# A change to a kernel

A Trainium2 kernel in raw Bass. Each change is traced through the code before it is run; then its result is given, and at the end why.

## The inputs

From the reference program:

~~~python
kernel_name = 'mk_cond_seq_d2_seqx_r2_9f001e'
~~~

The reference program's inputs, by name, type and shape:

~~~text
x: float32 [8, 512, 512]
cond_1024: float32 [8, 512]
mask_BxSxSx11_ik0: int32 [8, 512, 512, 11]
L0_cond_W_self: float32 [512, 1024]
L0_cond_b_self: float32 [512]
L0_cond_w_bias: float32 [11]
L0_cond_b_bias: float32 []
L0_cond_Wq: float32 [2, 512, 512]
L0_cond_bq: float32 [2, 512]
L0_cond_Wk: float32 [2, 512, 512]
L0_cond_bk: float32 [2, 512]
L0_cond_Wout: float32 [2, 16, 32, 512]
L0_cond_bout: float32 [2, 512]
L1_cond_ln_g: float32 [512]
L1_cond_ln_b: float32 [512]
L1_cond_Wg: float32 [512, 512]
L1_cond_bg: float32 [512]
L1_cond_Wb: float32 [512, 512]
L1_cond_bb: float32 [512]
L1_cond_Wqkv: float32 [1536, 512]
L1_cond_bqkv: float32 [1536]
L1_cond_Wp: float32 [512, 512]
L1_cond_bp: float32 [512]
L1_cond_W1: float32 [2048, 512]
L1_cond_b1: float32 [2048]
L1_cond_W2: float32 [512, 2048]
L1_cond_b2: float32 [512]
~~~

## The kernel

This version passes the check below. Parts that the changes do not touch are left out, as marked.

~~~python
from contextlib import ExitStack
import concourse.bass as bass
from concourse import mybir
F32 = mybir.dt.float32
F32R = mybir.dt.float32r
I32 = mybir.dt.int32
ALU = mybir.AluOpType
ACT = mybir.ActivationFunctionType
AX = mybir.AxisListType.X
P = 128
B, N, D = 8, 512, 512
H = 16
DH = D // H
L = 11
NK = 20
MP = 32
FC = D // P
NT = N // P
HC = P // DH
HK = H * NK
CK = HC * NK
NEG = -9000000000000000.0
EPS = 1e-5
ds = bass.ds
def sems(nc, ctx, names):
    return {n: ctx.enter_context(nc.semaphore(n)) for n in names.split()}
# ... lines 27 to 30 left out
def prologue(nc, t, d):
    with ExitStack() as ctx:
        def sb(name, shape, dt=F32):
            return ctx.enter_context(nc.sbuf_tensor(name, shape, dt))
# ... lines 35 to 48 left out
        ones64 = sb("ones64", [P, 64])
# ... lines 50 to 55 left out
        bank = ctx.enter_context(nc.psum_tensor("p_bank", [P, 8, 512], F32))
# ... lines 57 to 62 left out
        def _(sp):
            sp.wait_ge(s["zeroed"], 1)
            sp.dma_start(cond64[:, :, :], d["cond64"]).then_inc(s["cond_in"], 16)
            sp.dma_start(wself_raw[:, :, :], d["wself_t"].rearrange("(c p) o -> p c o", p=P)).then_inc(s["ld_wself"], 16)
            for c in range(FC):
                sp.dma_start(x20[:, c, :].rearrange("p (b m) -> p b m", b=B)[:, :, 0:NK],
                             d["x_t"][:, :, c, 0:NK].rearrange("b p m -> p b m")).then_inc(s["ld_x20"], 16)
            sp.dma_start(hot20[:, :], d["hot20"]).then_inc(s["ld_hot"], 16)
            sp.dma_start(wk[:, :, :, :], d["wk_t"].rearrange("e (c p) o -> p e c o", p=P)).then_inc(s["ld_wk"], 16)
            sp.dma_start(wq[:, :, :, :], d["wq"].rearrange("e (c p) o -> p e c o", p=P)).then_inc(s["ld_wq"], 16)
            sp.dma_start(wout[:, :, :, :], d["wout_t"].rearrange("e (c p) o -> p e c o", p=P)).then_inc(s["ld_wout"], 16)
            sp.dma_start(wg[:, :, :], d["wg_t"].rearrange("(c p) o -> p c o", p=P)).then_inc(s["ld_gb"], 16)
            sp.dma_start(wb[:, :, :], d["wb_t"].rearrange("(c p) o -> p c o", p=P)).then_inc(s["ld_gb"], 16)
            for e in range(2):
                for g in range(2):
                    sp.wait_ge(s["v_done"], 2 * e + g + 1)
                    for part in range(2):
                        sp.dma_start(d["v_rows"][part, e, g * P:(g + 1) * P, :],
                                     vparts[:, g, part, :].bitcast(F32)).then_inc(s["st_v"], 16)
                for f in range(FC):
                    i = FC * e + f
                    sp.wait_ge(s["m_done_dve"], FC * (i + 1))
                    sp.wait_ge(s["m_done_act"], FC * (i + 1))
                    sp.dma_start(d["m_rows"][:, :, f, e, :].rearrange("b p k -> p b k"),
                                 mout[:, i % 2, :, :]).then_inc((s["st_m0"], s["st_m1"])[i % 2], 16)
            sp.wait_ge(s["gb_step"], 6)
            sp.dma_start(d["gb_rows"][:, 0, :], gs8[:, :]).then_inc(s["st_gb"], 16)
            sp.dma_start(d["gb_rows"][:, 1, :], bs8[:, :]).then_inc(s["st_gb"], 16)
            sp.wait_ge(s["st_gb"], 32)
            sp.wait_ge(s["st_v"], 16 * 8)
            sp.wait_ge(s["st_m0"], 16 * FC)
            sp.wait_ge(s["st_m1"], 16 * FC)
        @block.gpsimd
        def _(pool):
            nc.gpsimd.memset(x20[:, :, :], 0.0).then_inc(s["zeroed"], 1)
            nc.gpsimd.memset(ones64[:, :], 1.0).then_inc(s["zeroed"], 1)
            nc.gpsimd.memset(kdiag[:, :, :, :], 0.0).then_inc(s["zeroed"], 1)
            pool.wait_ge(s["w1_hi"], 1)
            nc.gpsimd.tensor_tensor(t["w1l"][:, :, :], wself_raw[:, 0:FC, :], t["w1h"][:, :, :].bitcast(F32),
                                    ALU.subtract).then_inc(s["w1_split"], 1)
        @block.scalar
        def _(act):
            act.dma_start(bq64[:, :, :, :], d["bq64"]).then_inc(s["bq_in"], 16)
            act.dma_start(t["bself"][:, :], d["b_self"]).then_inc(s["ld_const"], 16)
            act.dma_start(bout2[:, :, :], d["bout"]).then_inc(s["ld_const"], 16)
            act.dma_start(t["ident"][:, :], d["ident"]).then_inc(s["ld_const"], 16)
            act.dma_start(t["hot"][:, :], d["hot"]).then_inc(s["ld_const"], 16)
            act.dma_start(t["wbias"][:, :], d["w_bias"].partition_broadcast(P)).then_inc(s["ld_const"], 16)
            act.dma_start(t["bbias"][:, :], d["b_bias"].partition_broadcast(P)).then_inc(s["ld_const"], 16)
            act.dma_start(bk[:, :, :], d["bk"]).then_inc(s["ld_small"], 16)
            for row, src in ((bg8, d["bg"]), (bb8, d["bb"]), (lng8, d["ln_g"]), (lnb8, d["ln_b"])):
                act.dma_start(row[:, :], src.partition_broadcast(B)).then_inc(s["ld_small"], 16)
            act.wait_ge(s["ld_const"], 16 * 6)
            for o in range(FC):
                act.wait_ge(s["sf_ready"], o + 1)
                nc.scalar.activation(sf20[:, o, :], bank[:, 4 + o, 0:B * MP], ACT.Identity,
                                     bias=t["bself"][:, o:o + 1]).then_inc(s["sf_done"], 1)
            for i in range(2 * FC):
                if i >= 2:
                    act.wait_ge((s["st_m0"], s["st_m1"])[i % 2], 16 * (i // 2))
                for h in range(FC):
                    act.wait_ge(s["m_ready"], 2 * (FC * i + h) + 2)
                    nc.scalar.activation(mout[:, i % 2, 4:8, h * CK:(h + 1) * CK],
                                         bank[:, 2 * (h % 2) + 1, 0:4 * CK].rearrange("p (b k) -> p b k", b=4),
                                         ACT.Copy).then_inc(s["m_done_act"], 1)
# ... lines 128 to 130 left out
            nc.vector.tensor_copy(t["sq"][:, :], bank[0:64, 0, :]).then_inc(s["sq_hi"], 1)
            dve.wait_ge(s["sq_hi"], 1)
            nc.vector.tensor_tensor(t["sq"][32:64, :], bank[32:64, 0, :], t["sq"][32:64, :].bitcast(F32),
                                    ALU.subtract).then_inc(s["sq_split"], 1)
# ... lines 135 to 210 left out
                nc.tensor.matmul(out, t["sq"][:, o * P:(o + 1) * P], z20[:, :], start=True, stop=False)
# ... lines 212 to 266 left out
def graph(nc, t, d):
    with ExitStack() as ctx:
        def sb(name, shape, dt=F32):
            return ctx.enter_context(nc.sbuf_tensor(name, shape, dt))
        xraw = sb("xraw", [P, FC, N])
        xh, xl = sb("xh", [P, FC, N], F32R), sb("xl", [P, FC, N], F32R)
        xn = sb("xn", [P, NT, D])
        adj = sb("adj", [P, NT * 2 * NK, L], I32)
        adjw = sb("adjw", [P, NT * 2 * NK, L])
        cnt, vb, mask, blocked, cadd = (sb(n, [P, NT, 2, NK]) for n in ("cnt", "vb", "mask", "blocked", "cadd"))
        m = sb("m", [P, FC, 2, HK])
        vdiag = sb("vdiag", [CK, 2, 2, FC, P], F32R)
        z = sb("z", [64, N], F32R)
        sf = sb("sf", [P, FC, N])
        ot = sb("ot", [P, FC, N])
        e = sb("e", [P, NT, 2, H, NK])
        mx, sm, rc = (sb(n, [P, NT, 2 * H]) for n in ("mx", "sm", "rc"))
        wth, wtl = sb("wth", [CK, 2, N], F32R), sb("wtl", [CK, 2, N], F32R)
        st = sb("st", [P, NT, 6])
        mv = sb("mv", [P, NT, 2])
        ve, rstd, mhalf = sb("ve", [P, NT]), sb("rstd", [P, NT]), sb("mhalf", [P, NT])
        ln = sb("ln", [P, NT, D])
        hout = sb("hout", [P, FC, N])
        gcol, bcol = sb("gcol", [P, FC, B]), sb("bcol", [P, FC, B])
        onesr = sb("onesr", [64, P], F32R)
        ones64 = sb("g_ones64", [P, 64])
        bank = ctx.enter_context(nc.psum_tensor("g_bank", [P, 8, 512], F32))
        s = sems(nc, ctx, "x_t_in x_in adj_in m_in v_in gb_in set_up xh_done xl_done rs_ready z_done sf_ready "
                          "sf_done adj_step sc_ready mult_done add_done mx_done sub_done exp_done sum_done "
                          "rc_done w_done wtr_ready wh_done wl_done att_mm att_done back_ready h_done "
                          "st_done mv_done ve_done rstd_done ln_done lnt_ready lnt_done h_stored t_stored")
        block = ctx.enter_context(nc.Block())
        def heads(x):
            return x.unsqueeze(2).broadcast_to([P, 2, H, NK])
        def keys(x):
            return x.unsqueeze(2).broadcast_to([P, 2 * H, NK])
        @block.sync
        def _(sp):
# ... lines 305 to 309 left out
            def load_first(b):
                sp.dma_start(xraw[:, :, :], d["x_t"][ds(b, 1)].rearrange("o p c n -> (o p) c n")).then_inc(s["x_t_in"], 16)
            def load_adj(b):
                sp.dma_start(adj[:, :, :], d["adj"][ds(b, 1)].rearrange("o p k l -> (o p) k l")).then_inc(s["adj_in"], 16)
            def load_m(b):
                sp.dma_start(m[:, :, :, :], d["m_rows"][ds(b, 1)].rearrange("o p c e k -> (o p) c e k")).then_inc(s["m_in"], 16)
            def load_v(b):
                for part in range(2):
                    for dr in range(2):
                        for j in range(HC):
                            sp.dma_start(
                                vdiag[NK * j:NK * j + NK, part, dr, :, DH * j:DH * j + DH].bitcast(F32),
                                d["v_rows"][part, dr, ds(b * MP, NK), :].rearrange(
                                    "m (c j g) -> m c j g", c=FC, j=HC)[:, :, j, :]).then_inc(s["v_in"], 16)
            def load_x(b):
                sp.dma_start(xn[:, :, :], d["x"][ds(b, 1)].rearrange("o (t p) f -> (o p) t f", p=P)).then_inc(s["x_in"], 16)
            def stores(b, at):
                sp.wait_ge(s["h_done"], at[0])
                sp.dma_start(d["h_rows"][ds(b, 1)].rearrange("o p t f -> (o p) t f"), xn[:, :, :]).then_inc(s["h_stored"], 16)
                sp.wait_ge(s["lnt_done"], at[0])
                sp.dma_start(d["t_rows"][ds(b, 1)].rearrange("o p c n -> (o p) c n"), hout[:, :, :]).then_inc(s["t_stored"], 16)
            load_first(0)
            load_adj(0)
            load_m(0)
            load_v(0)
            load_x(0)
            def step(b):
                const = isinstance(b, int)
                four, one16, eight = (b * k if const else sp.snap(b * k) for k in (4, 16, 8))
                prev = b - 1 if const else sp.snap(b - 1)
                sp.wait_ge(s["rs_ready"], b)
                sp.wait_ge(s["xl_done"], b)
                load_first(b)
                sp.wait_ge(s["adj_step"], 6 * b)
                load_adj(b)
                sp.wait_ge(s["sc_ready"], four)
                load_m(b)
                sp.wait_ge(s["att_mm"], eight)
                load_v(b)
                stores(prev, (four,))
                sp.wait_ge(s["h_stored"], one16)
                sp.wait_ge(s["ln_done"], four)
                load_x(b)
            step(1)
            with sp.Fori(2, B) as b:
                step(b)
            stores(B - 1, (4 * B,))
            sp.wait_ge(s["h_stored"], 16 * B)
            sp.wait_ge(s["t_stored"], 16 * B)
        @block.gpsimd
        def _(pool):
            nc.gpsimd.memset(vdiag[:, :, :, :, :].bitcast(F32), 0.0).then_inc(s["set_up"], 1)
            nc.gpsimd.memset(onesr[:, :].bitcast(F32), 1.0).then_inc(s["set_up"], 1)
            nc.gpsimd.memset(ones64[:, :], 1.0).then_inc(s["set_up"], 1)
            nc.gpsimd.memset(mhalf[:, :], -0.5).then_inc(s["set_up"], 1)
            def front(b):
                pool.wait_ge(s["xh_done"], b + 1)
                pool.wait_ge(s["sf_ready"], 4 * b)
                nc.gpsimd.tensor_tensor(xl[:, :, :], xraw[:, :, :], xh[:, :, :].bitcast(F32),
                                        ALU.subtract).then_inc(s["xl_done"], 1)
            def softmax(b):
                for i in range(NT + 2):
                    if i < NT:
                        pool.wait_ge(s["mult_done"], 4 * b + i + 1)
                        nc.gpsimd.tensor_tensor(e[:, i], e[:, i], heads(cadd[:, i]), ALU.add).then_inc(s["add_done"], 1)
                    if i >= 2:
                        pool.wait_ge(s["rc_done"], 4 * b + i - 1)
                        pool.wait_ge(s["exp_done"], 4 * b + i - 1)
                        v = e[:, i - 2].rearrange("p e h k -> p (e h) k")
                        nc.gpsimd.tensor_tensor(v, v, keys(rc[:, i - 2]), ALU.mult).then_inc(s["w_done"], 1)
            def back(b):
                pool.wait_ge(s["ve_done"], 2 * b + 2)
                nc.gpsimd.tensor_tensor(rstd[:, :], ve[:, :], mhalf[:, :], ALU.pow).then_inc(s["rstd_done"], 1)
            pool.wait_ge(s["set_up"], 4)
            front(0)
            softmax(0)
            def step(b):
                front(b)
                back(b - 1)
                softmax(b)
            step(1)
            with pool.Fori(2, B) as b:
                step(b)
            back(B - 1)
        @block.scalar
        def _(act):
            act.wait_ge(s["gb_in"], 16 * 2 * FC)
            def self_features(b):
                for o in range(FC):
                    act.wait_ge(s["sf_ready"], 4 * b + o + 1)
                    act.wait_ge(s["att_done"], 4 * b)
                    nc.scalar.activation(sf[:, o, :], bank[:, (o + 1) % 2, :], ACT.Identity,
                                         bias=t["bself"][:, o:o + 1]).then_inc(s["sf_done"], 1)
            def exps(b):
                for i in range(NT):
                    act.wait_ge(s["sub_done"], 4 * b + i + 1)
                    nc.scalar.activation(e[:, i], e[:, i], ACT.Exp).then_inc(s["exp_done"], 1)
            def weights_t(b):
                for i in range(2 * FC):
                    act.wait_ge(s["wtr_ready"], 8 * b + i + 1)
                    act.wait_ge(s["att_mm"], 8 * b + max(i - 1, 0))
                    nc.scalar.activation(wth[:, i % 2, :], bank[0:CK, 6 + i % 2, :], ACT.Copy).then_inc(s["wh_done"], 1)
            def scale_ln(b, prev16):
                act.wait_ge(s["t_stored"], prev16)
                for f in range(FC):
                    act.wait_ge(s["lnt_ready"], 4 * b + f + 1)
                    nc.scalar.activation(hout[:, f, :], bank[:, 6 + f % 2, :], ACT.Identity,
                                         bias=bcol[:, f, ds(b, 1)], scale=gcol[:, f, ds(b, 1)]).then_inc(s["lnt_done"], 1)
            self_features(0)
            exps(0)
            def step(b):
                weights_t(b - 1)
                self_features(b)
                scale_ln(b - 1, 16 * b - 16)
                exps(b)
            step(1)
            with act.Fori(2, B) as b:
                step(b)
            weights_t(B - 1)
            scale_ln(B - 1, 16 * B - 16)
        @block.vector
        def _(dve):
            def front(b):
                dve.wait_ge(s["x_t_in"], 16 * b + 16)
                dve.wait_ge(s["sf_ready"], 4 * b)
                nc.vector.tensor_copy(xh[:, :, :], xraw[:, :, :]).then_inc(s["xh_done"], 1)
            def nonzero_rows(b):
                dve.wait_ge(s["rs_ready"], b + 1)
                dve.wait_ge(s["sf_ready"], 4 * b)
                nc.vector.tensor_scalar(z[:, :], bank[0:64, 0, :], 0.0, t["hot"][:, ds(b, 1)],
                                        ALU.not_equal, ALU.mult).then_inc(s["z_done"], 1)
            def labels(b):
                dve.wait_ge(s["adj_in"], 16 * b + 16)
                dve.wait_ge(s["w_done"], 4 * b)
                flat = "p t e k -> p (t e k)"
                wl = t["wbias"][:, :].unsqueeze(1).broadcast_to([P, NT * 2 * NK, L])
                nc.vector.tensor_tensor(adjw[:, :, :], adj[:, :, :], wl, ALU.mult).then_inc(s["adj_step"], 1)
                nc.vector.tensor_reduce(cnt[:].rearrange(flat), adj[:, :, :], AX, ALU.add).then_inc(s["adj_step"], 1)
                dve.wait_ge(s["adj_step"], 6 * b + 1)
                nc.vector.tensor_reduce(vb[:].rearrange(flat), adjw[:, :, :], AX, ALU.add).then_inc(s["adj_step"], 1)
                dve.wait_ge(s["adj_step"], 6 * b + 2)
                nc.vector.tensor_scalar(mask[:].rearrange(flat), cnt[:].rearrange(flat), 0.0, None,
                                        ALU.is_gt).then_inc(s["adj_step"], 1)
                nc.vector.tensor_scalar(blocked[:].rearrange(flat), cnt[:].rearrange(flat), 0.0, NEG,
                                        ALU.is_le, ALU.mult).then_inc(s["adj_step"], 1)
                dve.wait_ge(s["adj_step"], 6 * b + 5)
                nc.vector.scalar_tensor_tensor(cadd[:].rearrange(flat), vb[:].rearrange(flat), t["bbias"][:, 0:1],
                                               blocked[:].rearrange(flat), ALU.add, ALU.add).then_inc(s["adj_step"], 1)
            def softmax(b):
                dve.wait_ge(s["adj_step"], 6 * b + 6)
                dve.wait_ge(s["wtr_ready"], 8 * b)
                for i in range(NT + 2):
                    if i < NT:
                        dve.wait_ge(s["sc_ready"], 4 * b + i + 1)
                        sc = bank[:, 2 + 2 * (i % 2):4 + 2 * (i % 2), 0:HK].rearrange("p e (h k) -> p e h k", h=H)
                        nc.vector.tensor_tensor(e[:, i], sc, heads(mask[:, i]), ALU.mult).then_inc(s["mult_done"], 1)
                    if 1 <= i <= NT:
                        v = e[:, i - 1].rearrange("p e h k -> p (e h) k")
                        dve.wait_ge(s["add_done"], 4 * b + i)
                        nc.vector.tensor_reduce(mx[:, i - 1], v, AX, ALU.max).then_inc(s["mx_done"], 1)
                        dve.wait_ge(s["mx_done"], 4 * b + i)
                        nc.vector.tensor_tensor(v, v, keys(mx[:, i - 1]), ALU.subtract).then_inc(s["sub_done"], 1)
                    if i >= 2:
                        v = e[:, i - 2].rearrange("p e h k -> p (e h) k")
                        dve.wait_ge(s["exp_done"], 4 * b + i - 1)
                        nc.vector.tensor_reduce(sm[:, i - 2], v, AX, ALU.add).then_inc(s["sum_done"], 1)
                        dve.wait_ge(s["sum_done"], 4 * b + i - 1)
                        nc.vector.reciprocal(rc[:, i - 2], sm[:, i - 2]).then_inc(s["rc_done"], 1)
            def attention(b):
                dve.wait_ge(s["sf_done"], 4 * b + 4)
                dve.wait_ge(s["back_ready"], 4 * b)
                for i in range(2 * FC + 1):
                    if i < 2 * FC:
                        dve.wait_ge(s["wh_done"], 8 * b + i + 1)
                        nc.vector.tensor_tensor(wtl[:, i % 2, :], bank[0:CK, 6 + i % 2, :],
                                                wth[:, i % 2, :].bitcast(F32), ALU.subtract).then_inc(s["wl_done"], 1)
                    if i >= 2 and i % 2 == 0:
                        c = i // 2 - 1
                        dve.wait_ge(s["att_mm"], 8 * b + 2 * c + 2)
                        nc.vector.scalar_tensor_tensor(ot[:, c, :], bank[:, (c + 1) % 2, :], t["boutc"][:, c:c + 1],
                                                       sf[:, c, :], ALU.add, ALU.add).then_inc(s["att_done"], 1)
            def residual_ln(b):
                dve.wait_ge(s["x_in"], 16 * b + 16)
                dve.wait_ge(s["lnt_ready"], 4 * b)
                for i in range(NT):
                    dve.wait_ge(s["back_ready"], 4 * b + i + 1)
                    nc.vector.scalar_tensor_tensor(xn[:, i, :], bank[:, 6 + i % 2, :], 0.0, xn[:, i, :],
                                                   ALU.max, ALU.add).then_inc(s["h_done"], 1)
                for i in range(NT):
                    dve.wait_ge(s["h_done"], 4 * b + i + 1)
                    if i:
                        dve.wait_ge(s["st_done"], 4 * b + i)
                    nc.vector.bn_stats(st[:, i, :], xn[:, i, :]).then_inc(s["st_done"], 1)
                    if i:
                        nc.vector.bn_aggr(mv[:, i - 1, :], st[:, i - 1, :]).then_inc(s["mv_done"], 1)
                dve.wait_ge(s["st_done"], 4 * b + NT)
                dve.wait_ge(s["mv_done"], 4 * b + NT - 1)
                nc.vector.tensor_scalar(ve[:, 0:NT - 1], mv[:, 0:NT - 1, 1], EPS, None, ALU.add).then_inc(s["ve_done"], 1)
                nc.vector.bn_aggr(mv[:, NT - 1, :], st[:, NT - 1, :]).then_inc(s["mv_done"], 1)
                dve.wait_ge(s["mv_done"], 4 * b + NT)
                nc.vector.tensor_scalar(ve[:, NT - 1:NT], mv[:, NT - 1:NT, 1], EPS, None, ALU.add).then_inc(s["ve_done"], 1)
                dve.wait_ge(s["rstd_done"], b + 1)
                for i in range(NT):
                    nc.vector.tensor_scalar(ln[:, i, :], xn[:, i, :], mv[:, i, 0:1], rstd[:, i:i + 1],
                                            ALU.subtract, ALU.mult).then_inc(s["ln_done"], 1)
            front(0)
            nonzero_rows(0)
            labels(0)
            softmax(0)
            def step(b):
                front(b)
                attention(b - 1)
                nonzero_rows(b)
                labels(b)
                residual_ln(b - 1)
                softmax(b)
            step(1)
            with dve.Fori(2, B) as b:
                step(b)
            attention(B - 1)
            residual_ln(B - 1)
        @block.tensor
        def _(pe):
            def self_features(b):
                pe.wait_ge(s["x_t_in"], 16 * b + 16)
                pe.wait_ge(s["att_done"], 4 * b)
                for f in range(FC):
                    last = nc.tensor.matmul(bank[0:64, 0, :], ones64[:, :], xraw[:, f, :],
                                            start=f == 0, stop=f == FC - 1)
                last.then_inc(s["rs_ready"], 1)
                pe.wait_ge(s["xh_done"], b + 1)
                pe.wait_ge(s["xl_done"], b + 1)
                for o in range(FC):
                    if o == 1:
                        pe.wait_ge(s["z_done"], b + 1)
                    if o >= 2:
                        pe.wait_ge(s["sf_done"], 4 * b + o - 1)
                    out, col = bank[:, (o + 1) % 2, :], slice(o * P, (o + 1) * P)
                    for f in range(FC):
                        mm3(nc, out, t["w1h"][:, f, col], t["w1l"][:, f, col], xh[:, f, :], xl[:, f, :], f == 0, False)
                    if o == 0:
                        pe.wait_ge(s["z_done"], b + 1)
                    nc.tensor.matmul(out, t["sq"][:, col], z[:, :], start=False, stop=True).then_inc(s["sf_ready"], 1)
            def scores(b):
                pe.wait_ge(s["m_in"], 16 * b + 16)
                pe.wait_ge(s["sf_done"], 4 * b + 4)
                for i in range(NT):
                    pe.wait_ge(s["mult_done"], 4 * b + max(i - 1, 0))
                    for dr in range(2):
                        out = bank[:, 2 + 2 * (i % 2) + dr, 0:HK]
                        for f in range(FC):
                            nc.tensor.matmul(out, sf[:, f, i * P:(i + 1) * P], m[:, f, dr, :],
                                             start=f == 0, stop=False)
                        last = nc.tensor.matmul(out, onesr[:, :],
                                                t["bias_rows"][:, ds(b, 1), dr, :].rearrange("p o k -> p (o k)"),
                                                start=False, stop=True)
                    last.then_inc(s["sc_ready"], 1)
            def attention(b):
                pe.wait_ge(s["w_done"], 4 * b + 4)
                pe.wait_ge(s["v_in"], 16 * 16 * b + 16 * 16)
                pe.wait_ge(s["sf_done"], 4 * b + 4)
                pe.wait_ge(s["lnt_done"], 4 * b)
                for i in range(2 * FC + 1):
                    if i < 2 * FC:
                        c, dr = divmod(i, 2)
                        if i >= 2:
                            pe.wait_ge(s["wl_done"], 8 * b + i - 1)
                        for n in range(NT):
                            last = nc.tensor.transpose(
                                bank[0:CK, 6 + i % 2, n * P:(n + 1) * P],
                                e[:, n, dr, HC * c:HC * c + HC, :].rearrange("p h k -> p (h k)"), t["ident"][:, :])
                        last.then_inc(s["wtr_ready"], 1)
                    if i >= 1:
                        k = i - 1
                        c, dr = divmod(k, 2)
                        pe.wait_ge(s["wl_done"], 8 * b + k + 1)
                        if dr == 0 and c >= 2:
                            pe.wait_ge(s["att_done"], 4 * b + c - 1)
                        last = mm3(nc, bank[:, (c + 1) % 2, :], vdiag[:, 0, dr, c, :], vdiag[:, 1, dr, c, :],
                                   wth[:, k % 2, :], wtl[:, k % 2, :], dr == 0, dr == 1)
                        last.then_inc(s["att_mm"], 1)
            def back(b):
                pe.wait_ge(s["att_done"], 4 * b + 4)
                pe.wait_ge(s["wl_done"], 8 * b + 8)
                for i in range(NT):
                    if i >= 2:
                        pe.wait_ge(s["h_done"], 4 * b + i - 1)
                    for f in range(FC):
                        last = nc.tensor.transpose(bank[:, 6 + i % 2, f * P:(f + 1) * P],
                                                   ot[:, f, i * P:(i + 1) * P], t["ident"][:, :])
                    last.then_inc(s["back_ready"], 1)
            def ln_t(b):
                pe.wait_ge(s["ln_done"], 4 * b + 4)
                pe.wait_ge(s["h_done"], 4 * b + 4)
                for f in range(FC):
                    if f >= 2:
                        pe.wait_ge(s["lnt_done"], 4 * b + f - 1)
                    for i in range(NT):
                        last = nc.tensor.transpose(bank[:, 6 + f % 2, i * P:(i + 1) * P],
                                                   ln[:, i, f * P:(f + 1) * P], t["ident"][:, :])
                    last.then_inc(s["lnt_ready"], 1)
            pe.wait_ge(s["set_up"], 4)
            self_features(0)
            scores(0)
            def step(b):
                attention(b - 1)
                self_features(b)
                back(b - 1)
                ln_t(b - 1)
                scores(b)
            step(1)
            with pe.Fori(2, B) as b:
                step(b)
            attention(B - 1)
            back(B - 1)
            ln_t(B - 1)
def split_weights(nc, t, d):
    with ExitStack() as ctx:
        raw = ctx.enter_context(nc.sbuf_tensor("w_raw", [P, 4, FC, D], F32))
# ... lines 629 to 634 left out
        def _(sp):
            for k in range(4):
                src = d["wqkv_t"][:, k, :] if k < 3 else d["wp_t"]
                sp.dma_start(raw[:, k], src.rearrange("(c p) o -> p c o", p=P)).then_inc(w_in[k], 16)
        @block.vector
        def _(dve):
            for k in range(4):
                dve.wait_ge(w_in[k], 16)
                nc.vector.tensor_copy(dst[k][0], raw[:, k]).then_inc(s["w_hi"], 1)
                dve.wait_ge(s["w_hi"], k + 1)
                nc.vector.tensor_tensor(dst[k][1], raw[:, k], dst[k][0].bitcast(F32), ALU.subtract).then_inc(s["w_lo"], 1)
def attention(nc, t, d):
    with ExitStack() as ctx:
        def sb(name, shape, dt=F32):
            return ctx.enter_context(nc.sbuf_tensor(name, shape, dt))
# ... lines 650 to 653 left out
        sq, sk = sb("sq_stack", [P, 2, HC, N], F32R), sb("sk_stack", [P, 2, HC, N], F32R)
# ... lines 655 to 662 left out
        ln = sb("ln2", [P, NT, D])
# ... lines 664 to 666 left out
        st, mv = sb("st2", [P, NT, 6]), sb("mv2", [P, NT, 2])
        ve, rstd, mhalf = sb("ve2", [P, NT]), sb("rstd2", [P, NT]), sb("mhalf2", [P, NT])
        bank = ctx.enter_context(nc.psum_tensor("a_bank", [P, 8, 512], F32))
        O, DEN = 4, 5
# ... lines 671 to 675 left out
        STK = 16 * 24
# ... lines 677 to 765 left out
                nc.gpsimd.tensor_tensor(rstd[:, :], ve[:, :], mhalf[:, :], ALU.pow).then_inc(s["rstd_done"], 1)
# ... lines 767 to 784 left out
        def _(act):
            act.wait_ge(s["ld_c"], 64)
            def project(b, c):
                g = 4 * b + c
                if not (isinstance(b, int) and g == 0):
                    prev = (b, c - 1) if c else (b - 1, FC - 1)
                    act.wait_ge(stk[prev[1] % 2], STK * (use(*prev) + 1))
                act.wait_ge(s["q_ready"], g + 1)
                nc.scalar.activation(qh[:, :], bank[:, 6, :], ACT.Identity, bias=bqc[:, c:c + 1]).then_inc(s["qh_done"], 1)
                act.wait_ge(s["k_ready"], g + 1)
                nc.scalar.activation(kh[:, :], bank[:, 7, :], ACT.Identity, bias=bkc[:, c:c + 1]).then_inc(s["kh_done"], 1)
            def shift_rows(b, c):
                g = 4 * b + c
                if not (isinstance(b, int) and g == 0):
                    prev = (b, c - 1) if c else (b - 1, FC - 1)
                    act.wait_ge(shf[prev[1] % 2], 32 * (use(*prev) + 1))
                act.wait_ge(s["sh_ready"], g + 1)
                nc.scalar.activation(shrow[:, :], bank[0:2 * HC, 2, :], ACT.Copy).then_inc(s["shrow_done"], 1)
            def exps(b, c):
                g = 4 * b + c
                for i in range(8):
                    if not (isinstance(b, int) and 8 * g + i - 3 <= 0):
                        act.wait_ge(s["pv_done"], 8 * g + i - 3)
                    for k in range(2):
                        act.wait_ge(s["et_ready"], 16 * g + 2 * i + k + 1)
                        nc.scalar.activation(pt[:, i % 4, k, :], bank[:, k, :], ACT.Exp).then_inc(s["exp_done"], 1)
            def batch(b, more):
                for c in range(FC):
                    shift_rows(b, c)
                    exps(b, c)
                    if c < 2 or more:
                        project(*ahead(b, c, 2))
            project(0, 0)
            project(0, 1)
            batch(0, True)
            with act.Fori(1, B - 1) as b:
                batch(b, True)
            batch(B - 1, False)
# ... lines 823 to 934 left out
        def _(pe):
# ... lines 936 to 959 left out
            def scores(b, c, i):
                g = 4 * b + c
                if i == 0:
                    pe.wait_ge(stk[c % 2], STK * (use(b, c) + 1))
                    pe.wait_ge(s["shrow_done"], g)
                if i < 2:
                    pe.wait_ge(s["emax_done"], 16 * g)
                else:
                    pe.wait_ge(s["emax_done"], 16 * g + i - 1)
                j, n = divmod(i, NT)
                nc.tensor.matmul(bank[:, 2 + i % 2, :], sq[0:3 * DH, c % 2, j, n * P:(n + 1) * P],
                                 sk[0:3 * DH, c % 2, j, :], start=True, stop=True).then_inc(s["e_ready"], 1)
# ... lines 972 to 1021 left out
            E_AT = [0, 3, 3, 3, 3, 2, 2, 0]
# ... lines 1023 to 1051 left out
def program(nc, d):
    d["gb_rows"] = nc.dram_tensor("gb_rows", [B, 2, D], F32, kind="Internal").ap()
    d["v_rows"] = nc.dram_tensor("v_rows", [2, 2, B * MP, D], F32, kind="Internal").ap()
    d["m_rows"] = nc.dram_tensor("m_rows", [B, P, FC, 2, HK], F32, kind="Internal").ap()
    d["h_rows"] = nc.dram_tensor("h_rows", [B, P, NT, D], F32, kind="Internal").ap()
    d["t_rows"] = nc.dram_tensor("t_rows", [B, P, FC, N], F32, kind="Internal").ap()
    t = {}
    with ExitStack() as outer:
        t["ident"] = outer.enter_context(nc.sbuf_tensor("ident", [P, P], F32))
        with ExitStack() as ctx:
            def sb(name, shape, dt=F32):
                return ctx.enter_context(nc.sbuf_tensor(name, shape, dt))
            t["w1h"], t["w1l"] = sb("w1h", [P, FC, D], F32R), sb("w1l", [P, FC, D], F32R)
            t["sq"] = sb("sq", [64, D], F32R)
            t["hot"] = sb("hot", [64, B])
            t["bself"], t["boutc"] = sb("bself", [P, FC]), sb("boutc", [P, FC])
            t["wbias"], t["bbias"] = sb("wbias", [P, L]), sb("bbias", [P, 1])
# ... lines 1069 to 1071 left out
        with ExitStack() as ctx:
            def wt(name, width):
                return ctx.enter_context(nc.sbuf_tensor(name, [P, FC, width], F32R))
# ... lines 1075 to 1078 left out
def kernel(**inputs):
# ... lines 1080 to 1088 left out
    adj = a["mask_BxSxSx11_ik0"]
# ... lines 1090 to 1100 left out
    hot = np.zeros((64, B), np.float32)
    for b in range(B):
        hot[b, b] = hot[32 + b, b] = 1.0
# ... lines 1104 to 1133 left out
    for name, v in arrays.items():
        v = np.ascontiguousarray(v)
        feed["in_" + name] = v
        drams[name] = nc.dram_tensor("in_" + name, v.shape, mb.dt.from_np(v.dtype), kind="ExternalInput").ap()
    d = dict(drams)
    d["out"] = nc.dram_tensor("out_y", (B, N, D), mb.dt.float32, kind="ExternalOutput").ap()
# ... lines 1140 to 1143 left out
~~~

## The check

Each version is built for the chip and then run in the instruction-level simulator with its race detector on. The run must end, and the outputs must be finite and agree with the reference within bounds. A version can fail by a data race, a semaphore race, a deadlock, NaN or inf, wrong values, a read of memory that it has not written, or a refusal by the build. The simulator fills memory that was never written with NaN and refuses most reads of bytes that still belong to an earlier tile. The race detector takes semaphore waits and drains, with what follows from them, as order. Queue order serves between TensorE's matmuls and transposes, except in the row-tile case below; on another engine it does not order a compute instruction's write after an earlier compute instruction's read, whatever the distance. It also counts as data races, when nothing orders them, two engines on one PSUM bank and 32-partition quadrant, reads included; two matmuls from different row tiles of one tiling mode into one bank and quadrant; and two Pool instructions in which different Q7 cores both read or both write the same 16 partitions, the cores being counted from each operand's start partition. A wait on an engine's compute instruction covers its earlier compute instructions. Most reads of SBUF or PSUM bytes last written under another tensor's name are refused, padding included.

## Change 1, to the kernel above

~~~diff
--- before.py
+++ after.py
@@ -277,25 +277,33 @@
         m = sb("m", [P, FC, 2, HK])
         vdiag = sb("vdiag", [CK, 2, 2, FC, P], F32R)
         z = sb("z", [64, N], F32R)
-        sf = sb("sf", [P, FC, N])
+        sf2 = sb("sf", [P, 2, FC, N])
         ot = sb("ot", [P, FC, N])
         e = sb("e", [P, NT, 2, H, NK])
         mx, sm, rc = (sb(n, [P, NT, 2 * H]) for n in ("mx", "sm", "rc"))
         wth, wtl = sb("wth", [CK, 2, N], F32R), sb("wtl", [CK, 2, N], F32R)
         st = sb("st", [P, NT, 6])
         mv = sb("mv", [P, NT, 2])
-        ve, rstd, mhalf = sb("ve", [P, NT]), sb("rstd", [P, NT]), sb("mhalf", [P, NT])
+        ve, rstd, nmr, mhalf = (sb(n, [P, NT]) for n in ("ve", "rstd", "nmr", "mhalf"))
         ln = sb("ln", [P, NT, D])
         hout = sb("hout", [P, FC, N])
         gcol, bcol = sb("gcol", [P, FC, B]), sb("bcol", [P, FC, B])
         onesr = sb("onesr", [64, P], F32R)
         ones64 = sb("g_ones64", [P, 64])
         bank = ctx.enter_context(nc.psum_tensor("g_bank", [P, 8, 512], F32))
-        s = sems(nc, ctx, "x_t_in x_in adj_in m_in v_in gb_in set_up xh_done xl_done rs_ready z_done sf_ready "
+        SFB = (0, 6, 7, 1)
+        s = sems(nc, ctx, "x_t_in x_in adj_in m_in v_in gb_in set_up xh_done xl_done rs_ready z_done adjw_done nmr_done sf_ready "
                           "sf_done adj_step sc_ready mult_done add_done mx_done sub_done exp_done sum_done "
                           "rc_done w_done wtr_ready wh_done wl_done att_mm att_done back_ready h_done "
                           "st_done mv_done ve_done rstd_done ln_done lnt_ready lnt_done h_stored t_stored")
         block = ctx.enter_context(nc.Block())
+        def steps(eng, step):
+            step(1, 1, False)
+            step(2, 0, False)
+            with eng.Fori(1, B // 2 - 1) as k:
+                step(2 * k + 1, 1, False)
+                step(2 * k + 2, 0, False)
+            step(B - 1, 1, True)
         def heads(x):
             return x.unsqueeze(2).broadcast_to([P, 2, H, NK])
         def keys(x):
@@ -323,37 +331,45 @@
                                     "m (c j g) -> m c j g", c=FC, j=HC)[:, :, j, :]).then_inc(s["v_in"], 16)
             def load_x(b):
                 sp.dma_start(xn[:, :, :], d["x"][ds(b, 1)].rearrange("o (t p) f -> (o p) t f", p=P)).then_inc(s["x_in"], 16)
-            def stores(b, at):
-                sp.wait_ge(s["h_done"], at[0])
+            def store_h(b, four):
+                sp.wait_ge(s["h_done"], four)
                 sp.dma_start(d["h_rows"][ds(b, 1)].rearrange("o p t f -> (o p) t f"), xn[:, :, :]).then_inc(s["h_stored"], 16)
-                sp.wait_ge(s["lnt_done"], at[0])
+            def store_t(b, four):
+                sp.wait_ge(s["lnt_done"], four)
                 sp.dma_start(d["t_rows"][ds(b, 1)].rearrange("o p c n -> (o p) c n"), hout[:, :, :]).then_inc(s["t_stored"], 16)
+            def step(b, par, last):
+                if not last:
+                    sp.wait_ge(s["rs_ready"], b + 1)
+                    load_first(b + 1)
+                    sp.wait_ge(s["adj_step"], 5 * b + 5)
+                    load_adj(b + 1)
+                if not (isinstance(b, int) and b == 1):
+                    store_t(b - 2, 4 * b - 4)
+                sp.wait_ge(s["att_mm"], 8 * b)
+                load_v(b)
+                store_h(b - 1, 4 * b)
+                sp.wait_ge(s["h_stored"], 16 * b)
+                sp.wait_ge(s["ln_done"], 4 * b)
+                load_x(b)
+                if not last:
+                    sp.wait_ge(s["sc_ready"], 4 * b + 4)
+                    load_m(b + 1)
             load_first(0)
             load_adj(0)
             load_m(0)
             load_v(0)
             load_x(0)
-            def step(b):
-                const = isinstance(b, int)
-                four, one16, eight = (b * k if const else sp.snap(b * k) for k in (4, 16, 8))
-                prev = b - 1 if const else sp.snap(b - 1)
-                sp.wait_ge(s["rs_ready"], b)
-                sp.wait_ge(s["xl_done"], b)
-                load_first(b)
-                sp.wait_ge(s["adj_step"], 6 * b)
-                load_adj(b)
-                sp.wait_ge(s["sc_ready"], four)
-                load_m(b)
-                sp.wait_ge(s["att_mm"], eight)
-                load_v(b)
-                stores(prev, (four,))
-                sp.wait_ge(s["h_stored"], one16)
-                sp.wait_ge(s["ln_done"], four)
-                load_x(b)
-            step(1)
-            with sp.Fori(2, B) as b:
-                step(b)
-            stores(B - 1, (4 * B,))
+            sp.wait_ge(s["xl_done"], 1)
+            sp.wait_ge(s["rs_ready"], 1)
+            load_first(1)
+            sp.wait_ge(s["adj_step"], 5)
+            load_adj(1)
+            sp.wait_ge(s["sc_ready"], 4)
+            load_m(1)
+            steps(sp, step)
+            store_t(B - 2, 4 * B - 4)
+            store_h(B - 1, 4 * B)
+            store_t(B - 1, 4 * B)
             sp.wait_ge(s["h_stored"], 16 * B)
             sp.wait_ge(s["t_stored"], 16 * B)
         @block.gpsimd
@@ -367,6 +383,11 @@
                 pool.wait_ge(s["sf_ready"], 4 * b)
                 nc.gpsimd.tensor_tensor(xl[:, :, :], xraw[:, :, :], xh[:, :, :].bitcast(F32),
                                         ALU.subtract).then_inc(s["xl_done"], 1)
+            def label_products(b):
+                pool.wait_ge(s["adj_in"], 16 * b + 16)
+                pool.wait_ge(s["adj_step"], 5 * b)
+                nc.gpsimd.tensor_tensor(adjw[:, :, :], adj[:, :, :], t["wbias"][:, :].unsqueeze(1).broadcast_to(
+                    [P, NT * 2 * NK, L]), ALU.mult).then_inc(s["adjw_done"], 1)
             def softmax(b):
                 for i in range(NT + 2):
                     if i < NT:
@@ -380,26 +401,41 @@
             def back(b):
                 pool.wait_ge(s["ve_done"], 2 * b + 2)
                 nc.gpsimd.tensor_tensor(rstd[:, :], ve[:, :], mhalf[:, :], ALU.pow).then_inc(s["rstd_done"], 1)
+            def step(b, par, last):
+                if not last:
+                    front(b + 1)
+                back(b - 1)
+                softmax(b)
+                if not last:
+                    label_products(b + 1)
             pool.wait_ge(s["set_up"], 4)
             front(0)
+            label_products(0)
+            front(1)
             softmax(0)
-            def step(b):
-                front(b)
-                back(b - 1)
-                softmax(b)
-            step(1)
-            with pool.Fori(2, B) as b:
-                step(b)
+            label_products(1)
+            steps(pool, step)
             back(B - 1)
         @block.scalar
         def _(act):
             act.wait_ge(s["gb_in"], 16 * 2 * FC)
-            def self_features(b):
+            def front(b):
+                act.wait_ge(s["x_t_in"], 16 * b + 16)
+                act.wait_ge(s["sf_ready"], 4 * b)
+                nc.scalar.activation(xh[:, :, :], xraw[:, :, :], ACT.Copy).then_inc(s["xh_done"], 1)
+            def self_features(b, par):
+                act.wait_ge(s["att_done"], 4 * b - 4 if not isinstance(b, int) else max(4 * b - 4, 0))
                 for o in range(FC):
                     act.wait_ge(s["sf_ready"], 4 * b + o + 1)
-                    act.wait_ge(s["att_done"], 4 * b)
-                    nc.scalar.activation(sf[:, o, :], bank[:, (o + 1) % 2, :], ACT.Identity,
+                    nc.scalar.activation(sf2[:, par, o, :], bank[:, SFB[o], :], ACT.Identity,
                                          bias=t["bself"][:, o:o + 1]).then_inc(s["sf_done"], 1)
+            def normalise(b):
+                act.wait_ge(s["lnt_ready"], 4 * b)
+                act.wait_ge(s["rstd_done"], b + 1)
+                act.wait_ge(s["nmr_done"], b + 1)
+                for i in range(NT):
+                    nc.scalar.activation(ln[:, i, :], xn[:, i, :], ACT.Identity, bias=nmr[:, i:i + 1],
+                                         scale=rstd[:, i:i + 1]).then_inc(s["ln_done"], 1)
             def exps(b):
                 for i in range(NT):
                     act.wait_ge(s["sub_done"], 4 * b + i + 1)
@@ -415,48 +451,48 @@
                     act.wait_ge(s["lnt_ready"], 4 * b + f + 1)
                     nc.scalar.activation(hout[:, f, :], bank[:, 6 + f % 2, :], ACT.Identity,
                                          bias=bcol[:, f, ds(b, 1)], scale=gcol[:, f, ds(b, 1)]).then_inc(s["lnt_done"], 1)
-            self_features(0)
+            def step(b, par, last):
+                self_features(b, par)
+                if not (isinstance(b, int) and b == 1):
+                    scale_ln(b - 2, 16 * b - 32)
+                if not last:
+                    front(b + 1)
+                weights_t(b - 1)
+                normalise(b - 1)
+                exps(b)
+            front(0)
+            self_features(0, 0)
+            front(1)
             exps(0)
-            def step(b):
-                weights_t(b - 1)
-                self_features(b)
-                scale_ln(b - 1, 16 * b - 16)
-                exps(b)
-            step(1)
-            with act.Fori(2, B) as b:
-                step(b)
+            steps(act, step)
+            scale_ln(B - 2, 16 * B - 32)
             weights_t(B - 1)
+            normalise(B - 1)
             scale_ln(B - 1, 16 * B - 16)
         @block.vector
         def _(dve):
-            def front(b):
-                dve.wait_ge(s["x_t_in"], 16 * b + 16)
-                dve.wait_ge(s["sf_ready"], 4 * b)
-                nc.vector.tensor_copy(xh[:, :, :], xraw[:, :, :]).then_inc(s["xh_done"], 1)
             def nonzero_rows(b):
                 dve.wait_ge(s["rs_ready"], b + 1)
                 dve.wait_ge(s["sf_ready"], 4 * b)
-                nc.vector.tensor_scalar(z[:, :], bank[0:64, 0, :], 0.0, t["hot"][:, ds(b, 1)],
+                nc.vector.tensor_scalar(z[:, :], bank[0:64, 1, :], 0.0, t["hot"][:, ds(b, 1)],
                                         ALU.not_equal, ALU.mult).then_inc(s["z_done"], 1)
             def labels(b):
                 dve.wait_ge(s["adj_in"], 16 * b + 16)
                 dve.wait_ge(s["w_done"], 4 * b)
                 flat = "p t e k -> p (t e k)"
-                wl = t["wbias"][:, :].unsqueeze(1).broadcast_to([P, NT * 2 * NK, L])
-                nc.vector.tensor_tensor(adjw[:, :, :], adj[:, :, :], wl, ALU.mult).then_inc(s["adj_step"], 1)
                 nc.vector.tensor_reduce(cnt[:].rearrange(flat), adj[:, :, :], AX, ALU.add).then_inc(s["adj_step"], 1)
-                dve.wait_ge(s["adj_step"], 6 * b + 1)
+                dve.wait_ge(s["adjw_done"], b + 1)
                 nc.vector.tensor_reduce(vb[:].rearrange(flat), adjw[:, :, :], AX, ALU.add).then_inc(s["adj_step"], 1)
-                dve.wait_ge(s["adj_step"], 6 * b + 2)
+                dve.wait_ge(s["adj_step"], 5 * b + 1)
                 nc.vector.tensor_scalar(mask[:].rearrange(flat), cnt[:].rearrange(flat), 0.0, None,
                                         ALU.is_gt).then_inc(s["adj_step"], 1)
                 nc.vector.tensor_scalar(blocked[:].rearrange(flat), cnt[:].rearrange(flat), 0.0, NEG,
                                         ALU.is_le, ALU.mult).then_inc(s["adj_step"], 1)
-                dve.wait_ge(s["adj_step"], 6 * b + 5)
+                dve.wait_ge(s["adj_step"], 5 * b + 4)
                 nc.vector.scalar_tensor_tensor(cadd[:].rearrange(flat), vb[:].rearrange(flat), t["bbias"][:, 0:1],
                                                blocked[:].rearrange(flat), ALU.add, ALU.add).then_inc(s["adj_step"], 1)
             def softmax(b):
-                dve.wait_ge(s["adj_step"], 6 * b + 6)
+                dve.wait_ge(s["adj_step"], 5 * b + 5)
                 dve.wait_ge(s["wtr_ready"], 8 * b)
                 for i in range(NT + 2):
                     if i < NT:
@@ -475,7 +511,7 @@
                         nc.vector.tensor_reduce(sm[:, i - 2], v, AX, ALU.add).then_inc(s["sum_done"], 1)
                         dve.wait_ge(s["sum_done"], 4 * b + i - 1)
                         nc.vector.reciprocal(rc[:, i - 2], sm[:, i - 2]).then_inc(s["rc_done"], 1)
-            def attention(b):
+            def attention(b, par):
                 dve.wait_ge(s["sf_done"], 4 * b + 4)
                 dve.wait_ge(s["back_ready"], 4 * b)
                 for i in range(2 * FC + 1):
@@ -487,10 +523,9 @@
                         c = i // 2 - 1
                         dve.wait_ge(s["att_mm"], 8 * b + 2 * c + 2)
                         nc.vector.scalar_tensor_tensor(ot[:, c, :], bank[:, (c + 1) % 2, :], t["boutc"][:, c:c + 1],
-                                                       sf[:, c, :], ALU.add, ALU.add).then_inc(s["att_done"], 1)
+                                                       sf2[:, par, c, :], ALU.add, ALU.add).then_inc(s["att_done"], 1)
             def residual_ln(b):
                 dve.wait_ge(s["x_in"], 16 * b + 16)
-                dve.wait_ge(s["lnt_ready"], 4 * b)
                 for i in range(NT):
                     dve.wait_ge(s["back_ready"], 4 * b + i + 1)
                     nc.vector.scalar_tensor_tensor(xn[:, i, :], bank[:, 6 + i % 2, :], 0.0, xn[:, i, :],
@@ -509,48 +544,46 @@
                 dve.wait_ge(s["mv_done"], 4 * b + NT)
                 nc.vector.tensor_scalar(ve[:, NT - 1:NT], mv[:, NT - 1:NT, 1], EPS, None, ALU.add).then_inc(s["ve_done"], 1)
                 dve.wait_ge(s["rstd_done"], b + 1)
-                for i in range(NT):
-                    nc.vector.tensor_scalar(ln[:, i, :], xn[:, i, :], mv[:, i, 0:1], rstd[:, i:i + 1],
-                                            ALU.subtract, ALU.mult).then_inc(s["ln_done"], 1)
-            front(0)
+                nc.vector.scalar_tensor_tensor(nmr[:, :], mv[:, :, 0], -1.0, rstd[:, :],
+                                               ALU.mult, ALU.mult).then_inc(s["nmr_done"], 1)
+            def step(b, par, last):
+                attention(b - 1, 1 - par)
+                residual_ln(b - 1)
+                softmax(b)
+                if not last:
+                    nonzero_rows(b + 1)
+                    labels(b + 1)
             nonzero_rows(0)
             labels(0)
             softmax(0)
-            def step(b):
-                front(b)
-                attention(b - 1)
-                nonzero_rows(b)
-                labels(b)
-                residual_ln(b - 1)
-                softmax(b)
-            step(1)
-            with dve.Fori(2, B) as b:
-                step(b)
-            attention(B - 1)
+            nonzero_rows(1)
+            labels(1)
+            steps(dve, step)
+            attention(B - 1, 1)
             residual_ln(B - 1)
         @block.tensor
         def _(pe):
             def self_features(b):
                 pe.wait_ge(s["x_t_in"], 16 * b + 16)
-                pe.wait_ge(s["att_done"], 4 * b)
+                if not (isinstance(b, int) and b == 0):
+                    pe.wait_ge(s["att_done"], 4 * b - 4)
+                    pe.wait_ge(s["h_done"], 4 * b - 4)
                 for f in range(FC):
-                    last = nc.tensor.matmul(bank[0:64, 0, :], ones64[:, :], xraw[:, f, :],
+                    last = nc.tensor.matmul(bank[0:64, 1, :], ones64[:, :], xraw[:, f, :],
                                             start=f == 0, stop=f == FC - 1)
                 last.then_inc(s["rs_ready"], 1)
                 pe.wait_ge(s["xh_done"], b + 1)
                 pe.wait_ge(s["xl_done"], b + 1)
                 for o in range(FC):
-                    if o == 1:
+                    if o == FC - 1:
                         pe.wait_ge(s["z_done"], b + 1)
-                    if o >= 2:
-                        pe.wait_ge(s["sf_done"], 4 * b + o - 1)
-                    out, col = bank[:, (o + 1) % 2, :], slice(o * P, (o + 1) * P)
+                    out, col = bank[:, SFB[o], :], slice(o * P, (o + 1) * P)
                     for f in range(FC):
                         mm3(nc, out, t["w1h"][:, f, col], t["w1l"][:, f, col], xh[:, f, :], xl[:, f, :], f == 0, False)
-                    if o == 0:
-                        pe.wait_ge(s["z_done"], b + 1)
-                    nc.tensor.matmul(out, t["sq"][:, col], z[:, :], start=False, stop=True).then_inc(s["sf_ready"], 1)
-            def scores(b):
+                for o in range(FC):
+                    nc.tensor.matmul(bank[:, SFB[o], :], t["sq"][:, o * P:(o + 1) * P], z[:, :],
+                                     start=False, stop=True).then_inc(s["sf_ready"], 1)
+            def scores(b, par):
                 pe.wait_ge(s["m_in"], 16 * b + 16)
                 pe.wait_ge(s["sf_done"], 4 * b + 4)
                 for i in range(NT):
@@ -558,7 +591,7 @@
                     for dr in range(2):
                         out = bank[:, 2 + 2 * (i % 2) + dr, 0:HK]
                         for f in range(FC):
-                            nc.tensor.matmul(out, sf[:, f, i * P:(i + 1) * P], m[:, f, dr, :],
+                            nc.tensor.matmul(out, sf2[:, par, f, i * P:(i + 1) * P], m[:, f, dr, :],
                                              start=f == 0, stop=False)
                         last = nc.tensor.matmul(out, onesr[:, :],
                                                 t["bias_rows"][:, ds(b, 1), dr, :].rearrange("p o k -> p (o k)"),
@@ -567,7 +600,7 @@
             def attention(b):
                 pe.wait_ge(s["w_done"], 4 * b + 4)
                 pe.wait_ge(s["v_in"], 16 * 16 * b + 16 * 16)
-                pe.wait_ge(s["sf_done"], 4 * b + 4)
+                pe.wait_ge(s["sf_done"], (4 * b + 8) if not isinstance(b, int) else min(4 * b + 8, 4 * B))
                 pe.wait_ge(s["lnt_done"], 4 * b)
                 for i in range(2 * FC + 1):
                     if i < 2 * FC:
@@ -600,7 +633,7 @@
                     last.then_inc(s["back_ready"], 1)
             def ln_t(b):
                 pe.wait_ge(s["ln_done"], 4 * b + 4)
-                pe.wait_ge(s["h_done"], 4 * b + 4)
+                pe.wait_ge(s["sf_done"], (4 * b + 12) if not isinstance(b, int) else min(4 * b + 12, 4 * B))
                 for f in range(FC):
                     if f >= 2:
                         pe.wait_ge(s["lnt_done"], 4 * b + f - 1)
@@ -608,18 +641,18 @@
                         last = nc.tensor.transpose(bank[:, 6 + f % 2, i * P:(i + 1) * P],
                                                    ln[:, i, f * P:(f + 1) * P], t["ident"][:, :])
                     last.then_inc(s["lnt_ready"], 1)
+            def step(b, par, last):
+                self_features(b)
+                if not (isinstance(b, int) and b == 1):
+                    ln_t(b - 2)
+                attention(b - 1)
+                back(b - 1)
+                scores(b, par)
             pe.wait_ge(s["set_up"], 4)
             self_features(0)
-            scores(0)
-            def step(b):
-                attention(b - 1)
-                self_features(b)
-                back(b - 1)
-                ln_t(b - 1)
-                scores(b)
-            step(1)
-            with pe.Fori(2, B) as b:
-                step(b)
+            scores(0, 0)
+            steps(pe, step)
+            ln_t(B - 2)
             attention(B - 1)
             back(B - 1)
             ln_t(B - 1)
~~~

### Trace

**Step 1. Hunks in order.**
- Declarations: `sf` becomes `sf2` with two halves. `nmr`, `SFB = (0, 6, 7, 1)`, `adjw_done`, `nmr_done` and the `steps` helper are added.
- Sync: `stores` splits into `store_h` and `store_t`. Loads of batch b+1 move into step b. The waits on `rs_ready` and `adj_step` change, and the `xl_done` wait stays only before `load_first(1)`.
- Pool: `label_products` writes `adjw`, and `front` runs one batch ahead.
- Scalar: it gains `front` (`xh`) and `normalise` (`ln`), and `scale_ln` lags by two batches.
- Vector: it loses `front`, the `adjw` product and the `ln` pass. It reads row sums from bank 1 and adds `nmr`.
- Tensor: self features use banks 0, 6, 7, 1 and the z matmuls go last. The order becomes `self_features(b)`, `ln_t(b-2)`, `attention(b-1)`, `back(b-1)`, `scores(b, par)`.

**Step 2. Loop coverage.** `steps` runs b=1 and b=2, then `Fori(1, 3)` gives k=1 with b=3,4 and k=2 with b=5,6, then b=7. Every batch occurs once. Parity is 1 for odd b and 0 for even b. `attention(b - 1, 1 - par)` reads half 0 for batch 0 at b=1, half 1 for batch 1 at b=2, and `attention(B - 1, 1)` reads half 1 for batch 7. These match what was written.

**Step 3. Can `sf2[:, par]` be overwritten early?** At b=2 Scalar writes half 0. The readers of batch 0 are `scores(0)` on TensorE and the `ot` instructions on Vector. `att_done >= 4*2-4 = 4` covers the latter. `sf_ready >= 9` comes from a later TensorE instruction than `scores(0)`, which covers the former. At b=7 the values are 24 and 29, and the same argument holds. This one closes.

**Step 4. PSUM banks 0, 1, 6, 7.** `self_features(2)` waits for `att_done >= 4` and `h_done >= 4`, so batch 0's `ot` reads and the residual reads of banks 6/7 are over. `attention(0)` waited for `sf_done >= 8`, so the batch 1 feature reads are over. At b=3 the `lnt_done >= 4` wait in `attention(1)` covers `scale_ln(0)`. Within a batch, the Vector read of row sums in bank 1 is closed by `if o == FC - 1: pe.wait_ge(s["z_done"], b + 1)`, because `SFB[3]` is 1. Each feature group has its own bank, so opening the groups one after another and finishing them with z clears no other group's bits. The Trainium skill's PSUM page makes the zero region one bank by the written quadrants. The body of `mm3` is left out.

`ln_t(0)` in step 2 waits for `sf_done >= 12`, so batch 2's features have left banks 6 and 7 before the transposes arrive. For `ln_t(6)` the wait is `min(36, 32) = 32`, which is reachable.

**Step 5. Deadlock?** At b=1 TensorE runs `self_features(1)`, which needs `xh_done >= 2` and `xl_done >= 2`. Both come from `front(1)` in the Scalar and Pool preambles. `attention(0)` needs `sf_done >= 8`, the first work of Scalar's step 1. `normalise(0)` then needs `nmr_done >= 1`, and Vector supplies it in `residual_ln(0)` after Pool's `back(0)`. Pool reaches `back(0)` after `front(2)`, which needs `xh_done >= 3`. Scalar issues that before `weights_t(0)`, once `load_first(2)` has landed and `sf_ready >= 8`. At b=2 `scale_ln(0)` meets `ln_t(0)`, which precedes `attention(1)` on TensorE. At the end `ln_t(6)`, `attention(7)`, `back(7)`, `ln_t(7)` pair with `scale_ln(6)`, `weights_t(7)`, `normalise(7)`, `scale_ln(7)`. No cycle appears.

**Step 6. Labels.** `labels(b)` makes five increments: cnt, vb, mask, blocked, cadd. The constants 5b+1, 5b+4 and 5b+5 match. `adjw` is written by Pool, and `adjw_done >= b + 1` precedes its reduction. The rewrite for batch 1 waits for `adj_step >= 5`. `load_adj(1)` also waits for 5, which covers the `adj` readers on both engines, since vb waited for the product. This is clean.

**Step 7. `nmr`, `ln` and `xn`.** `nmr` is written after `rstd_done` and read after `nmr_done`. All `mv` entries precede `rstd` through `ve_done`. The next `nmr` write follows `x_in >= 16b+16`, and `load_x(b)` followed `ln_done >= 4b`, so Scalar's reads are over. `ln` is rewritten after `lnt_ready >= 4b`. All new Scalar operands lie in SBUF and are legal for it. The growth is about 8 KiB per partition, which is small.

**Step 8. Who protects `xraw` now?** For each batch `xraw` is read by the TensorE row sums, by Scalar's `xh` copy and by Pool's `xl` subtraction. The old sync step waited for both `rs_ready` and `xl_done`. The new step has only:
`sp.wait_ge(s["rs_ready"], b + 1)`
`load_first(b + 1)`

Does another chain imply `xl_done >= b + 1`? For b=2, sync has already waited for `sc_ready >= 8`. `scores(1)` waited on `mult_done` of batch 1, and Vector reached that after `rstd_done >= 1`. On Pool, `back(0)` follows `front(2)`, so a wait on it covers `xl` of batch 2. From b=2 on, that chain closes the question.

**Step 9. The same question at b=1.** Here `load_first(2)` overwrites batch 1's `xraw`. Sync has seen `xl_done >= 1`, `rs_ready >= 1`, `adj_step >= 5`, `sc_ready >= 4` and now `rs_ready >= 2`. Pool's order is `front(0)`, `label_products(0)`, `front(1)`, `softmax(0)`.

`rs_ready = 2` comes from the row sums at the head of `self_features(1)`. Before them TensorE waited for `x_t_in >= 32`, `att_done >= 0`, `h_done >= 0`, in `scores(0)` for `m_in >= 16`, `sf_done >= 4` and `mult_done` up to 2, and earlier for `set_up >= 4` and batch 0's `x_t_in`, `xh_done`, `xl_done` and `z_done`. The waits `xh_done >= 2` and `xl_done >= 2` stand after the row sums.

**Step 10. Could `mult_done = 2` carry Pool's `front(1)`?** Vector issues the multiplication for i=0, then the one for i=1 before its first `add_done` wait. Ahead of these stand `adj_step >= 5`, whose Pool input is `adjw_done >= 1`, and `wtr_ready >= 0`. `label_products(0)` precedes `front(1)` on Pool, so it proves nothing about it. Scalar's `sf_done = 4` likewise precedes its own `front(1)`.

Hence neither the `xh` copy nor the `xl` subtraction of batch 1 is ordered before the DMA of batch 2 into the same bytes. No semaphore path exists. `front(1)` on Pool even waits for Scalar's whole copy first, while the row sums are only four matmuls.

**Step 11. Forecast.** The waits and operands traced elsewhere hold. The unordered pair is `load_first(2)` writing `xraw` against batch 1's reads in Scalar's and Pool's `front(1)`. It lies early in the graph phase and is missing on every schedule, so a detector that counts semaphores as order should report it. Wrong values could follow only if the DMA lands early, and the race ranks ahead of that. The expectation is a data race.

Verdict before the run: it fails with a data race (chance of passing: 6 in 100).

### Result

The version was refused by the build.

~~~text
AssertionError: tensor_tensor on nc.gpsimd: mult with in0 dt.int32, in1 dt.float32 and out dt.float32 has no Pool-engine datapath: with a floating-point out the Pool engine runs only pow, or add, subtract and mult on floating-point inputs (neuron-cc: NCC_IBIR766 "the Pool engine only supports pow/add/subtract/mult for float TensorTensor", or NCC_IXCG966 / NCC_IXCG083 when in0 is a 32- or 64-bit integer); use nc.vector.tensor_tensor
  line 1104, in program: graph(nc, t, d)
  line 375, in graph: @block.gpsimd
  line 413, in _: label_products(0)
  line 389, in label_products: nc.gpsimd.tensor_tensor(adjw[:, :, :], adj[:, :, :], t["wbias"][:, :].unsqueeze(1).broadcast_to(
~~~

## Trying a fix

The build refuses `label_products(0)`: on `nc.gpsimd`, a `mult` with in0 `adj` (int32), in1 the broadcast `t["wbias"]` (float32) and out `adjw` (float32) has no Pool datapath. As the message puts it, a floating-point result there needs floating-point inputs, or `pow`. The original made this product in `nc.vector.tensor_tensor`; change 1 moved it to Pool. The other printed Pool `tensor_tensor` calls have float inputs. The product can run where mixed types are legal. Vector is proven by the original line, and a Pool cast would add a second pass and its own wait. `adjw_done` stays, now incremented by Vector. Behind the refusal stands the race of trace steps 9 and 10: `load_first(2)` overwrites `xraw` after `rs_ready >= 2` alone. It needs `xl_done >= b + 1`, which carries `xh_done >= b + 1` too.

~~~diff
--- before.py
+++ after.py
@@ -341,4 +341,5 @@
                 if not last:
                     sp.wait_ge(s["rs_ready"], b + 1)
+                    sp.wait_ge(s["xl_done"], b + 1)
                     load_first(b + 1)
                     sp.wait_ge(s["adj_step"], 5 * b + 5)
@@ -384,9 +385,4 @@
                 nc.gpsimd.tensor_tensor(xl[:, :, :], xraw[:, :, :], xh[:, :, :].bitcast(F32),
                                         ALU.subtract).then_inc(s["xl_done"], 1)
-            def label_products(b):
-                pool.wait_ge(s["adj_in"], 16 * b + 16)
-                pool.wait_ge(s["adj_step"], 5 * b)
-                nc.gpsimd.tensor_tensor(adjw[:, :, :], adj[:, :, :], t["wbias"][:, :].unsqueeze(1).broadcast_to(
-                    [P, NT * 2 * NK, L]), ALU.mult).then_inc(s["adjw_done"], 1)
             def softmax(b):
                 for i in range(NT + 2):
@@ -407,12 +403,8 @@
                 back(b - 1)
                 softmax(b)
-                if not last:
-                    label_products(b + 1)
             pool.wait_ge(s["set_up"], 4)
             front(0)
-            label_products(0)
             front(1)
             softmax(0)
-            label_products(1)
             steps(pool, step)
             back(B - 1)
@@ -481,4 +473,6 @@
                 dve.wait_ge(s["w_done"], 4 * b)
                 flat = "p t e k -> p (t e k)"
+                wl = t["wbias"][:, :].unsqueeze(1).broadcast_to([P, NT * 2 * NK, L])
+                nc.vector.tensor_tensor(adjw[:, :, :], adj[:, :, :], wl, ALU.mult).then_inc(s["adjw_done"], 1)
                 nc.vector.tensor_reduce(cnt[:].rearrange(flat), adj[:, :, :], AX, ALU.add).then_inc(s["adj_step"], 1)
                 dve.wait_ge(s["adjw_done"], b + 1)
~~~

The product returns to a form that built before; `adjw_done >= b + 1` still precedes the `vb` reduction, and `adj_step >= 5 * b` in the preceding `softmax` protects `adjw` from its rewrite. The added `xl_done` wait is met by `front(b)`, one Pool step earlier, so it closes no cycle. The build stopped before Scalar, Vector and TensorE were traced, so another refusal, such as over register expressions in the paired loop, or a race may still show. A pass is more likely than not. Chance of passing: 77 in 100.

The patched version passed the check.

The run confirms that the build accepts the product on Vector and that the check finds no race in the whole version; it was not run on a chip. No run tested the `xl_done` wait alone. The patch cures the fault, but gives up one part of the change: Pool no longer shares the label work with Vector. A float copy of `adj` made before the product could keep it on Pool.

## Why change 1 failed

The deciding rule is the message's: beside `pow`, Pool's `tensor_tensor` with a floating-point out does not take a 32- or 64-bit integer as in0. `adj` is declared `I32`, while `adjw` takes the default `F32`. Before the change the product was issued on Vector, so the Pool rule never applied to it.

The race of steps 9 and 10 was never run by itself. Its rule is that a DMA may overwrite `xraw` only after all three readers, and `rs_ready` speaks for the row sums alone. Before the change, sync also waited for `xl_done` before each `load_first` but that of batch 0.

On a chip. The build refuses this version, so no program exists and nothing reaches a chip.

The trace in hindsight. Step 6 went wrong. It followed `adjw_done` and the five `adj_step` increments, then closed with "This is clean". It did not ask whether a multiplication legal on Vector stays legal on Pool. Step 7 checked that the new Scalar operands were legal, but no step did so for the new Pool instruction.

Steps 9 and 10 recount correctly: none of sync's waits before `load_first(2)` carries `front(1)` of Scalar or Pool. The patched version closes it with `sp.wait_ge(s["xl_done"], b + 1)`: Pool's subtraction follows `xh_done`, so both readers are covered. The forecast of step 11 was wrong: it expected a data race, but a build refusal comes before any race.

To carry over. When an elementwise instruction moves from Vector to Pool, look up the declared dtype of each input and of the output first. By the message, a `tensor_tensor` with a floating-point out runs on Pool only as `pow`, or as add, subtract or mult on floating-point inputs.
